# A change to a kernel

A Trainium2 kernel in raw Bass. Each change is traced through the code before it is run; then its result is given, and at the end why.

## The inputs

From the reference program:

~~~python
kernel_name = 'mk_conv_seq_d2_conv_nhwc64_3f072b'
~~~

The reference program's inputs, by name, type and shape:

~~~text
x: float32 [2, 256, 64, 64]
L0_conv_w_theta: float32 [128, 256]
L0_conv_b_theta: float32 [128]
L0_conv_w_phi: float32 [128, 256]
L0_conv_b_phi: float32 [128]
L0_conv_w_g: float32 [128, 256]
L0_conv_b_g: float32 [128]
L0_conv_w_out: float32 [256, 128]
L0_conv_b_out: float32 [256]
L1_conv_norm1_g: float32 [256]
L1_conv_norm1_b: float32 [256]
L1_conv_qkv_w: float32 [768, 256]
L1_conv_qkv_b: float32 [768]
L1_conv_rpb_table: float32 [225, 8]
L1_conv_proj_w: float32 [256, 256]
L1_conv_proj_b: float32 [256]
L1_conv_gaze_w: float32 [9, 9, 1, 256]
L1_conv_gaze_b: float32 [256]
L1_conv_norm2_g: float32 [256]
L1_conv_norm2_b: float32 [256]
L1_conv_fc1_w: float32 [1024, 256]
L1_conv_fc1_b: float32 [1024]
L1_conv_fc2_w: float32 [256, 1024]
L1_conv_fc2_b: float32 [256]
~~~

## The kernel

This version passes the check below. Parts that the changes do not touch are left out, as marked.

~~~python
from contextlib import ExitStack
import concourse.bass as bass
from concourse import mybir
F32 = mybir.dt.float32
BF16 = mybir.dt.bfloat16
ALU = mybir.AluOpType
ACT = mybir.ActivationFunctionType
X = mybir.AxisListType.X
P = 128
B, C, H, W = 2, 256, 64, 64
PIX = H * W
CH = C // 2
KT = C // P
LK = CH * H
HALF = W
CHUNK = 512
ROWS = CHUNK // W
CHUNKS = PIX // CHUNK
# ... lines 19 to 26 left out
WS = 8
NH = 8
HD = C // NH
HP = NH // 2
HID = 1024
# ... lines 32 to 37 stand in the diff
_n = 0
for _name, _w in (("b_g", 1), ("b_out", KT), ("norm1_g", KT), ("norm1_b", KT), ("qkv_b", 3 * KT), ("proj_b", KT),
                  ("gaze_b", KT), ("norm2_g", KT), ("norm2_b", KT), ("fc1_b", FT), ("fc2_b", KT)):
    VEC[_name] = _n
    _n += _w
NVEC = _n
def nonlocal_part(nc, x, wqk, bqk, wg, wout, vec, ident, x1):
    with ExitStack() as ctx:
        def sb(name, shape, dt=F32):
            return ctx.enter_context(nc.sbuf_tensor(name, shape, dt))
        def sem(name):
            return ctx.enter_context(nc.semaphore(name))
# ... lines 50 to 53 left out
        vec_sb = sb("vec_sb1", [P, NVEC])
# ... lines 55 to 74 left out
        sT = ctx.enter_context(nc.psum_tensor("sT", [P, 2, 2, 512], F32))
# ... lines 76 to 78 left out
        weights_landed = sem("weights_landed")
        x_landed = [sem("x_landed0"), sem("x_landed1")]
# ... lines 81 to 103 left out
        out_projected = sem("out_projected")
        res_landed = sem("res_landed")
        y_ready = sem("y_ready")
        y_stored = sem("y_stored")
        LOADS = 6
        block = ctx.enter_context(nc.Block())
# ... lines 110 to 146 left out
            def weigh(unit, u, buf, first=False):
                for k, low in enumerate((low_ready, low_ready2)):
                    pe.wait_ge(low, unit + 1)
                    for t in range(QT):
                        out = acc[:, t // 2, (t % 2) * VX:(t % 2 + 1) * VX]
                        cols = slice(k * GROUP + t * P, k * GROUP + (t + 1) * P)
                        nc.tensor.matmul(out, p_high[:, buf, cols], g_sb[:, 2 * u + k, :],
                                         start=first and k == 0 and t % 2 == 0, stop=False, skip_group_check=True)
                        last = nc.tensor.matmul(out[:, 0:W + 1], p_low[:, buf, cols], g_sb[:, 2 * u + k, 0:W + 1],
                                                start=False, stop=False, skip_group_check=True)
                last.then_inc(pv_done, 1)
# ... lines 158 to 268 left out
        def _(pool):
            for s in (qk_biased, split_done, g_ready, g_projected, normed, neg_ready, y_ready):
                pool.sem_inc(s, 1)
            pool.sem_inc(y_stored, 16)
            with pool.Fori(0, B * GROUPS * UNITS // 4) as i:
                for buf in range(4):
                    pool.wait_ge(high_ready, 4 * i + buf + 1)
                    nc.gpsimd.tensor_tensor(p_low[:, buf, GROUP:], probs[:, buf % 2, GROUP:], p_high[:, buf, GROUP:],
                                            ALU.subtract).then_inc(low_ready2, 1)
        @block.vector
        def _(dve):
# ... lines 280 to 300 left out
            def group(grp, g, ahead):
# ... lines 302 to 331 left out
                scale = tiles(rden[:]).to_broadcast([P, 2, 2, W])
# ... lines 333 to 353 left out
            with dve.Fori(0, B) as b:
                nc.vector.memset(q2[HALF:P, :].bitcast(F32), 0.0)
                with dve.Fori(0, CHUNKS) as c:
                    chunk = b * CHUNKS + c
                    def bias(hh):
# ... lines 359 to 382 left out
                    rows = g_sb[:, bass.ts(c, ROWS)]
                    nc.vector.scalar_tensor_tensor(rows[:, :, W + 1:VX], s_max[:, 0].rearrange("p (r w) -> p r w", w=W),
                                                   vec_sb[:, VEC["b_g"]:VEC["b_g"] + 1], rows[:, :, 0:W],
                                                   ALU.add, ALU.subtract).then_inc(g_ready, 1)
                with dve.Fori(0, MAXCH // 2) as i:
                    for k in range(2):
                        maximum(b * GROUPS * MAXCH, 2 * i + k, k)
                negate(b * GROUPS)
                write_shift(b * GROUPS, 0)
# ... lines 392 to 410 stand in the diff
        eps = sb("eps", [P, 1])
        x_in = sb("x_in", [P, 2, KT, CHUNK])
        xc = sb("xc", [P, KT, CHUNK])
        sq = sb("sq", [P, KT, CHUNK])
        std = sb("std", [P, CHUNK])
        rstd = sb("rstd", [P, CHUNK])
        xh = sb("xh", [P, KT, CHUNK])
        xn = sb("xn", [P, KT, CHUNK])
# ... lines 419 to 444 stand in the diff
        squared = sem("squared")
        var_done = sem("var_done")
        std_done = sem("std_done")
        rstd_done = sem("rstd_done")
        scaled = sem("scaled")
        xn_ready = sem("xn_ready")
# ... lines 451 to 457 stand in the diff
        amax_done = sem("amax_done")
        shifted = sem("shifted")
        exped = sem("exped")
        den_done = sem("den_done")
        rden_done = sem("rden_done2")
        att_ready = sem("att_ready")
        transposed = sem("transposed")
        attT_ready = sem("attT_ready")
# ... lines 466 to 501 stand in the diff
                sp.dma_start(x_in[:, k], x1[b].rearrange("(k p) n -> p k n", p=P)[
                    :, :, bass.ts(i, CHUNK)]).then_inc(x_landed[k], 16)
# ... lines 504 to 530 stand in the diff
                    a = att[:, p % 2].rearrange("p (g m) -> p g m", g=NH)
                    nc.gpsimd.tensor_tensor(a, a, amax[:, p % 2].unsqueeze(2).to_broadcast([P, NH, WS * WS]),
                                            ALU.subtract).then_inc(shifted, 1)
                def normalise(p):
                    pool.wait_ge(rden_done, it * PAIRS + p + 1)
# ... lines 536 to 544 left out
        def _(pe):
            def norm(n, src, landed):
                landed()
                pe.wait_ge(centered, n + 1)
                for kt in range(KT):
                    last = nc.tensor.matmul(pj[0][:], mean_w[:], src(kt), start=kt == 0, stop=kt == KT - 1)
                last.then_inc(mean_done, 1)
                pe.wait_ge(squared, n + 1)
                for kt in range(KT):
                    last = nc.tensor.matmul(pj[1][:], mean_w[:], sq[:, kt], start=kt == 0, stop=kt == KT - 1)
                last.then_inc(var_done, 1)
            def qkv(it, n):
                def project(bank, col):
                    for kt in range(KT):
                        last = nc.tensor.matmul(bank[:], qkvw_sb[:, kt, col:col + P], xn[:, kt],
                                                start=kt == 0, stop=kt == KT - 1)
                    last.then_inc(projected, 1)
                pe.wait_ge(xn_ready, n + 2)
                for ct in range(KT):
                    project(pj[ct], ct * P)
# ... lines 565 to 575 stand in the diff
                            last = nc.tensor.matmul(pj[h][:, p * C:(p + 1) * C], xn[:, kt, t:t + P],
                                                    qkvw_sb[:, kt, 2 * C:3 * C], start=kt == 0, stop=kt == KT - 1)
                    last.then_inc(projected, 1)
            def scores(wp, p):
                pe.wait_ge(att_biased, wp + 1)
# ... lines 581 to 587 left out
            def turn(wp, p):
                pe.wait_ge(att_ready, wp + 1)
                pe.wait_ge(attT_ready, wp + 1)
# ... lines 591 to 597 stand in the diff
                pe.sem_inc(weighing, 1)
                for w in range(2):
                    for h in range(NH):
# ... lines 601 to 607 stand in the diff
            pe.wait_ge(weights_landed, 16 * LOADS)
            pe.wait_ge(setup_done, 3)
            with pe.Fori(0, B) as b:
# ... lines 611 to 619 stand in the diff
                        pe.wait_ge(q_ready[1], it + 1)
                        pe.wait_ge(k_ready[1], it + 1)
                        pe.wait_ge(k_ready[0], it + 1)
                        wp = it * PAIRS
                        scores(wp, 0)
                        scores(wp + 1, 1)
                        pe.wait_ge(vt_ready, it * 2 + 4)
                        for p in range(PAIRS):
                            if p + 2 < PAIRS:
# ... lines 629 to 672 stand in the diff
            act.wait_ge(setup_done, 3)
            def norm(n, dst):
                act.wait_ge(centered, n + 2)
                nc.scalar.activation(sq[:], xc[:], ACT.Square).then_inc(squared, 1)
                act.wait_ge(var_done, n + 1)
                nc.scalar.activation(std[:], pj[1][:], ACT.Sqrt, bias=eps[:]).then_inc(std_done, 1)
                act.wait_ge(scaled, n + 2)
                dst()
            def affine(g, bias, order):
                for kt in range(KT):
                    src = xh[:, kt]
                    dst = xn[:, kt]
                    if order:
# ... lines 686 to 695 stand in the diff
                        rows = slice(32 * r, 32 * r + 32)
                        last = nc.scalar.activation(qm_head(rows, 0, r), pj[0][rows, :].rearrange(
                            "p (c t) -> p c t", c=WS), ACT.Identity, scale=SCALE, bias=qb4[rows, 0:1])
# ... lines 699 to 708 stand in the diff
                    def copy_turned(p):
                        act.wait_ge(transposed, it * PAIRS + p + 3)
                        act.wait_ge(attended, it * PAIRS + p + 1)
                        nc.scalar.copy(attT[:, p % 2], tp[p % 2][:]).then_inc(attT_ready, 1)
                    exponent(0)
                    exponent(1)
                    for p in range(PAIRS):
                        copy_turned(p)
# ... lines 717 to 748 stand in the diff
                for kt in range(KT):
                    last = nc.vector.tensor_tensor(xc[:, kt], src(kt), pj[0][:], ALU.subtract)
                last.then_inc(centered, 1)
                dve.wait_ge(std_done, n + 1)
                nc.vector.reciprocal(rstd[:], std[:]).then_inc(rstd_done, 1)
                dve.wait_ge(rstd_done, n + 1)
                dve.wait_ge(xn_ready, n + 1)
                for kt in range(KT):
                    last = nc.vector.tensor_tensor(xh[:, kt], xc[:, kt], rstd[:], ALU.mult)
                last.then_inc(scaled, 1)
            with dve.Fori(0, B) as b:
# ... lines 760 to 766 stand in the diff
                            last = nc.vector.tensor_scalar(qm_head(rows, 1, r), pj[1][rows, :].rearrange(
                                "p (c t) -> p c t", c=WS), SCALE, qb4[rows, 1:2], ALU.mult, ALU.add)
# ... lines 769 to 783 stand in the diff
                            wp = it * PAIRS + p
                            dve.wait_ge(att_scored, wp + 1)
                            dve.wait_ge(transposed, wp + 1)
# ... lines 787 to 795 left out
                        def denominators(p):
                            wp = it * PAIRS + p
# ... lines 798 to 800 left out
                            dve.wait_ge(den_done, wp + 1)
                            nc.vector.reciprocal(rden[:, p % 2], den[:, p % 2]).then_inc(rden_done, 1)
                        bias_and_max(0)
                        bias_and_max(1)
                        for p in range(PAIRS):
# ... lines 806 to 841 stand in the diff
    from concourse.bass_utils import run_bass_kernel_spmd
    a = {k: np.asarray(v) for k, v in inputs.items()}
    L0, L1 = "L0_conv_", "L1_conv_"
    def cols(v):
        return v.reshape(-1, P).T
    vec = np.concatenate([cols(v) for v in (
        a[L0 + "b_g"], a[L0 + "b_out"], a[L1 + "norm1_g"], a[L1 + "norm1_b"], a[L1 + "qkv_b"], a[L1 + "proj_b"],
        a[L1 + "gaze_b"], a[L1 + "norm2_g"], a[L1 + "norm2_b"], a[L1 + "fc1_b"], a[L1 + "fc2_b"])], axis=1)
    at = np.stack(np.meshgrid(np.arange(WS), np.arange(WS), indexing="ij")).reshape(2, -1)
# ... lines 851 to 856 stand in the diff
        "bqk": np.broadcast_to(np.concatenate([a[L0 + "b_theta"], a[L0 + "b_phi"]]), (P, 2 * CH)),
        "wg": a[L0 + "w_g"].T,
# ... lines 859 to 869 stand in the diff
    nc = bacc.Bacc("TRN2", target_bir_lowering=False, num_devices=1)
    fed, args = {}, []
# ... lines 872 to 879 left out
~~~

## The check

Each version is built for the chip and then run in the instruction-level simulator with its race detector on. The run must end, and the outputs must be finite and agree with the reference within bounds. A version can fail by a data race, a semaphore race, a deadlock, NaN or inf, wrong values, a read of memory that it has not written, or a refusal by the build. The simulator fills memory that was never written with NaN and refuses most reads of bytes that still belong to an earlier tile. The race detector takes semaphore waits and drains, with what follows from them, as order. Queue order serves between TensorE's matmuls and transposes, except in the row-tile case below; on another engine it does not order a compute instruction's write after an earlier compute instruction's read, whatever the distance. It also counts as data races, when nothing orders them, two engines on one PSUM bank and 32-partition quadrant, reads included; two matmuls from different row tiles of one tiling mode into one bank and quadrant; and two Pool instructions in which different Q7 cores both read or both write the same 16 partitions, the cores being counted from each operand's start partition. A wait on an engine's compute instruction covers its earlier compute instructions. Most reads of SBUF or PSUM bytes last written under another tensor's name are refused, padding included.

## Change 1, to the kernel above

~~~diff
--- before.py
+++ after.py
@@ -32,6 +32,10 @@
 FT = HID // P
 GK = 9
 PADW = W + GK - 1
+QC = P // 4
+GE = (GK + 1) // 2
+BANDS = 4
+LINE = 128
 EPS = 1e-5
 SCALE = 4.0
 VEC = {}
@@ -392,19 +396,15 @@
                 with dve.Fori(0, GROUPS - 1) as g:
                     group(b * GROUPS + g, g, True)
                 group(b * GROUPS + GROUPS - 1, GROUPS - 1, False)
-def swin_part(nc, x1, qkvw, bv, rpb, projw, gaze, fc1w, fc2w, vec, ident, out):
+def window_part(nc, x1, qkvw, bv, rpb, vec, ident, v_img, o_att):
     with ExitStack() as ctx:
         def sb(name, shape, dt=F32):
-            return ctx.enter_context(nc.sbuf_tensor(name, shape, dt))
+            return ctx.enter_context(nc.sbuf_tensor("window_" + name, shape, dt))
         def sem(name):
-            return ctx.enter_context(nc.semaphore(name))
+            return ctx.enter_context(nc.semaphore("window_" + name))
         qkvw_sb = sb("qkvw_sb", [P, KT, 3 * C])
         bv_sb = sb("bv_sb", [P, C])
         rpb_sb = sb("rpb_sb", [P, HP * WS * WS])
-        projw_sb = sb("projw_sb", [P, KT, C])
-        gaze_sb = sb("gaze_sb", [P, KT, GK * GK])
-        fc1w_sb = sb("fc1w_sb", [P, KT, HID])
-        fc2w_sb = sb("fc2w_sb", [P, FT, C])
         vec_sb = sb("vec_sb2", [P, NVEC])
         ident_sb = sb("ident_sb2", [P, P])
         mean_w = sb("mean_w", [P, P])
@@ -419,26 +419,21 @@
         qm = sb("qm", [P, KT, 2, W // WS, 2, WS * WS])
         qb4 = sb("qb4", [P, KT])
         k_sb = sb("k_sb", [P, KT, CHUNK])
-        vt = sb("vt", [P, 4, C])
+        vt = sb("vt", [P, 2, 4, C])
         att = sb("att", [P, 2, CHUNK])
         amax = sb("amax", [P, 2, NH])
         den = sb("den", [P, 2, NH])
         rden = sb("rden2", [P, 2, NH])
         attT = sb("attT", [P, 2, CHUNK])
-        vimg = sb("vimg", [P, KT, PADW, PADW])
-        osum = sb("osum", [P, KT, PIX])
-        x2 = sb("x2", [P, KT, CHUNK])
-        hid = sb("hid", [P, FT, CHUNK])
-        y = sb("y2", [P, KT, CHUNK])
+        o_sb = sb("o_sb", [P, 2, KT, CHUNK])
         def bank(name):
-            return ctx.enter_context(nc.psum_tensor(name, [P, 512], F32))
+            return ctx.enter_context(nc.psum_tensor("window_" + name, [P, 512], F32))
         pj = [bank("pj0"), bank("pj1")]
         sc = [bank("sc0"), bank("sc1")]
         tp = [bank("tp0"), bank("tp1")]
         ob = [bank("ob0"), bank("ob1")]
         weights_landed = sem("weights_landed2")
         setup_done = sem("setup_done")
-        padding_done = sem("padding_done")
         x_landed = [sem("xin_landed0"), sem("xin_landed1")]
         mean_done = sem("mean_done")
         centered = sem("centered")
@@ -451,7 +446,6 @@
         projected = sem("projected")
         q_ready = [sem("q_ready0"), sem("q_ready1")]
         k_ready = [sem("k_ready0"), sem("k_ready1")]
-        vi_ready = [sem("vi_ready0"), sem("vi_ready1")]
         vt_ready = sem("vt_ready")
         att_scored = sem("att_scored")
         att_biased = sem("att_biased")
@@ -466,36 +460,23 @@
         weighing = sem("weighing")
         attended = sem("attended")
         o_copied = sem("o_copied")
-        tapped = sem("tapped")
-        out_projected = sem("out_projected2")
-        x2_ready = sem("x2_ready")
-        fc1_done = sem("fc1_done")
-        hid_ready = sem("hid_ready")
-        fc2_done = sem("fc2_done")
-        y_ready = sem("y_ready2")
-        y_stored = sem("y_stored2")
-        LOADS = 9
-        NTAP = GK * GK
+        v_stored = [sem("v_stored0"), sem("v_stored1")]
+        o_stored = [sem("o_stored0"), sem("o_stored1")]
+        LOADS = 5
         PAIRS = 4
-        SLOTS = 8
+        SLOTS = 6
         def v(name, kt=0):
             return vec_sb[:, VEC[name] + kt:VEC[name] + kt + 1]
         def win(t):
             return t.rearrange("p (c r s) -> p r c s", c=W // WS, r=WS)
+        def v_col(h):
+            return (2 * (h % 4) + h // 4) * HD
         def qm_head(rows, kt, r):
             return qm[rows, kt, r // 2, :, r % 2, :]
-        def v_rows(kt, i):
-            return vimg[:, kt, GK // 2:GK // 2 + H, GK // 2:GK // 2 + W].rearrange(
-                "p (r i) (s c) -> p i c r s", i=WS, c=WS)[:, bass.ds(i, 1)].squeeze(1)
-        def o_rows(kt, i):
-            return osum[:, kt].rearrange("p (r i s c) -> p i c r s", r=WS, i=WS, s=WS)[:, bass.ds(i, 1)].squeeze(1)
         block = ctx.enter_context(nc.Block())
         @block.sync
         def _(sp):
             for dst, src in ((qkvw_sb[:], qkvw.rearrange("(k p) o -> p k o", p=P)), (bv_sb[:], bv), (rpb_sb[:], rpb),
-                             (projw_sb[:], projw.rearrange("(k p) o -> p k o", p=P)), (gaze_sb[:], gaze),
-                             (fc1w_sb[:], fc1w.rearrange("(k p) o -> p k o", p=P)),
-                             (fc2w_sb[:], fc2w.rearrange("(k p) o -> p k o", p=P)),
                              (vec_sb[:], vec), (ident_sb[:], ident)):
                 sp.dma_start(dst, src).then_inc(weights_landed, 16)
             def load(b, i, k):
@@ -504,27 +485,24 @@
             with sp.Fori(0, B) as b:
                 with sp.Fori(0, CHUNKS // 2) as i:
                     for k in range(2):
-                        sp.wait_ge(centered, b * 2 * CHUNKS + 2 * i + 1)
+                        it = b * CHUNKS + 2 * i + k
+                        sp.wait_ge(centered, it + 1)
                         load(b, 2 * i + k, k)
-                with sp.Fori(0, CHUNKS // 2) as i:
-                    for k in range(2):
-                        n = b * CHUNKS + 2 * i + k
-                        if k == 0:
-                            sp.wait_ge(x2_ready, b * CHUNKS + 2 * i + 1)
-                            sp.wait_ge(centered, (b * 2 + 1) * CHUNKS + 1)
-                            load(b, 2 * i, 0)
-                            load(b, 2 * i + 1, 1)
-                        sp.wait_ge(y_ready, n + 2)
-                        sp.dma_start(out[b].rearrange("(k p) n -> p k n", p=P)[:, :, bass.ts(2 * i + k, CHUNK)],
-                                     y[:]).then_inc(y_stored, 16)
-            sp.wait_ge(y_stored, 16 * (B * CHUNKS + 1))
+                        sp.wait_ge(vt_ready, it * 2 + 4)
+                        rows = v_img[b].rearrange("q (r i) (s c) n -> i c r s q n", i=WS, c=WS)[bass.ds(2 * i + k, 1)]
+                        for c in range(W // WS):
+                            half = slice(64 * (c % 2), 64 * (c % 2) + 64)
+                            for q in range(4):
+                                sp.dma_start(rows[0, c, :, :, q], vt[half, k, c // 2, 64 * q:64 * q + 64]).then_inc(
+                                    v_stored[k], 16)
+            for k in range(2):
+                sp.wait_ge(v_stored[k], 16 * 32 * (B * CHUNKS // 2) + 1)
+                sp.wait_ge(o_stored[k], 16 * (B * CHUNKS // 2) + 1)
         @block.gpsimd
         def _(pool):
-            for s in (centered, scaled, xn_ready, vt_ready, vt_ready, o_copied, x2_ready, y_ready, fc2_done,
-                      att_biased, att_biased, transposed, transposed, attT_ready, attT_ready, attended, attended,
-                      tapped, tapped, hid_ready, hid_ready):
+            for s in (centered, scaled, xn_ready, vt_ready, vt_ready, o_copied, att_biased, att_biased, transposed,
+                      transposed, attT_ready, attT_ready, attended, attended, *v_stored, *o_stored):
                 pool.sem_inc(s, 1)
-            pool.sem_inc(y_stored, 16)
             with pool.Fori(0, B * CHUNKS) as it:
                 def subtract(p):
                     pool.wait_ge(amax_done, it * PAIRS + p + 1)
@@ -565,11 +543,8 @@
                 for ct in range(KT):
                     pe.wait_ge(q_ready[ct], it + 1)
                     project(pj[ct], C + ct * P)
-                for ct in range(KT):
-                    pe.wait_ge(k_ready[ct], it + 1)
-                    project(pj[ct], 2 * C + ct * P)
                 for h in range(2):
-                    pe.wait_ge(vi_ready[h], it + 1)
+                    pe.wait_ge(k_ready[h], it + 1)
                     for p in range(2):
                         t = (2 * h + p) * P
                         for kt in range(KT):
@@ -591,7 +566,7 @@
                 for hp in range(HP):
                     last = nc.tensor.transpose(tp[p % 2][:, hp * P:(hp + 1) * P], att[:, p % 2, hp * P:(hp + 1) * P], ident_sb[:])
                 last.then_inc(transposed, 1)
-            def weigh(it, wp, p):
+            def weigh(it, wp, p, k):
                 pe.wait_ge(attT_ready, wp + 3)
                 if p == 0:
                     pe.wait_ge(o_copied, it + 1)
@@ -601,7 +576,7 @@
                         r = h % 4
                         col = (p * KT + h // 4) * 64
                         last = nc.tensor.matmul(ob[w][32 * r:32 * r + 32, col:col + 64],
-                                                vt[64 * w:64 * w + 64, p, h * HD:(h + 1) * HD],
+                                                vt[64 * w:64 * w + 64, k, p, v_col(h):v_col(h) + HD],
                                                 attT[64 * w:64 * w + 64, p % 2, h * 64:(h + 1) * 64],
                                                 start=True, stop=True)
                 last.then_inc(attended, 1)
@@ -611,9 +586,9 @@
                 with pe.Fori(0, CHUNKS // 2) as i:
                     for k in range(2):
                         it = b * CHUNKS + 2 * i + k
-                        n = b * 2 * CHUNKS + 2 * i + k
+                        n = it
                         def landed():
-                            pe.wait_ge(x_landed[k], 16 * (b * CHUNKS + i + 1))
+                            pe.wait_ge(x_landed[k], 16 * (b * CHUNKS // 2 + i + 1))
                             pe.wait_ge(vt_ready, it * 2 + 2)
                         norm(n, lambda kt: x_in[:, k, kt], landed)
                         qkv(it, n)
@@ -629,44 +604,8 @@
                                 scores(wp + p + 2, p + 2)
                             turn(wp + p, p)
                             if p:
-                                weigh(it, wp + p - 1, p - 1)
-                        weigh(it, wp + PAIRS - 1, PAIRS - 1)
-                with pe.Fori(0, CHUNKS // 2) as i:
-                    for k in range(2):
-                        it = b * CHUNKS + 2 * i + k
-                        n = (b * 2 + 1) * CHUNKS + 2 * i + k
-                        pe.wait_ge(tapped, (b + 1) * NTAP * KT + 2)
-                        pe.wait_ge(vt_ready, (b + 1) * CHUNKS * 2 + 2)
-                        pe.wait_ge(y_ready, it + 1)
-                        for ct in range(KT):
-                            for kt in range(KT):
-                                last = nc.tensor.matmul(pj[ct][:], projw_sb[:, kt, ct * P:(ct + 1) * P],
-                                                        o_rows(kt, 2 * i + k).rearrange("p c r s -> p r c s"), start=kt == 0,
-                                                        stop=kt == KT - 1)
-                        last.then_inc(out_projected, 1)
-                        norm(n, lambda kt: x2[:, kt], lambda: pe.wait_ge(x2_ready, it + 2))
-                        pe.wait_ge(xn_ready, n + 2)
-                        banks = sc + tp
-                        def fc1(ft):
-                            if ft >= 4:
-                                pe.wait_ge(hid_ready, it * FT + ft - 1)
-                            for kt in range(KT):
-                                last = nc.tensor.matmul(banks[ft % 4][:], fc1w_sb[:, kt, ft * P:(ft + 1) * P],
-                                                        xn[:, kt], start=kt == 0, stop=kt == KT - 1)
-                            last.then_inc(fc1_done, 1)
-                        def fc2(ft):
-                            pe.wait_ge(hid_ready, it * FT + ft + 3)
-                            for ct in range(KT):
-                                last = nc.tensor.matmul(ob[ct][:], fc2w_sb[:, ft, ct * P:(ct + 1) * P], hid[:, ft],
-                                                        start=ft == 0, stop=ft == FT - 1)
-                            if ft == FT - 1:
-                                last.then_inc(fc2_done, 1)
-                        for ft in range(FT):
-                            fc1(ft)
-                            if ft >= 2:
-                                fc2(ft - 2)
-                        fc2(FT - 2)
-                        fc2(FT - 1)
+                                weigh(it, wp + p - 1, p - 1, k)
+                        weigh(it, wp + PAIRS - 1, PAIRS - 1, k)
         @block.scalar
         def _(act):
             act.wait_ge(weights_landed, 16 * LOADS)
@@ -686,10 +625,10 @@
                         src, dst = src.rearrange("p (r c s) -> p r c s", r=WS, s=WS), win(dst)
                     last = nc.scalar.activation(dst, src, ACT.Identity, scale=v(g, kt), bias=v(bias, kt))
                 last.then_inc(xn_ready, 1)
-            with act.Fori(0, B) as b:
-                with act.Fori(0, CHUNKS) as i:
-                    it = b * CHUNKS + i
-                    n = b * 2 * CHUNKS + i
+            with act.Fori(0, B) as b, act.Fori(0, CHUNKS // 2) as i:
+                for k in range(2):
+                    it = b * CHUNKS + 2 * i + k
+                    n = it
                     norm(n, lambda: affine("norm1_g", "norm1_b", True))
                     act.wait_ge(projected, it * SLOTS + 1)
                     for r in range(4):
@@ -699,10 +638,6 @@
                     last.then_inc(q_ready[0], 1)
                     act.wait_ge(projected, it * SLOTS + 3)
                     nc.scalar.activation(k_sb[:, 0], pj[0][:], ACT.Identity, bias=v("qkv_b", 2)).then_inc(k_ready[0], 1)
-                    act.wait_ge(projected, it * SLOTS + 5)
-                    act.wait_ge(tapped, b * NTAP * KT + 2)
-                    nc.scalar.activation(v_rows(0, i), pj[0][:].rearrange("p (c r s) -> p c r s", c=WS, r=WS),
-                                         ACT.Identity, bias=v("qkv_b", 4)).then_inc(vi_ready[0], 1)
                     def exponent(p):
                         act.wait_ge(shifted, it * PAIRS + p + 1)
                         nc.scalar.activation(att[:, p % 2], att[:, p % 2], ACT.Exp).then_inc(exped, 1)
@@ -717,32 +652,25 @@
                         if p + 2 < PAIRS:
                             exponent(p + 2)
                     act.wait_ge(attended, (it + 1) * PAIRS + 2)
+                    act.wait_ge(o_stored[k], 16 * (b * CHUNKS // 2 + i) + 1)
                     for w in range(2):
                         for kt in range(KT):
                             src = ob[w][:].rearrange("p (q k r s) -> p k q r s", k=KT, r=WS, s=WS)[:, kt]
-                            dst = o_rows(kt, i).rearrange("p (q w) r s -> p w q r s", w=2)[:, w]
+                            dst = o_sb[:, k, kt].rearrange("p (r s q w) -> p w q r s", r=WS, s=WS, w=2)[:, w]
                             last = nc.scalar.activation(dst, src, ACT.Identity, bias=v("gaze_b", kt))
                     last.then_inc(o_copied, 1)
-                with act.Fori(0, CHUNKS) as i:
-                    it = b * CHUNKS + i
-                    norm((b * 2 + 1) * CHUNKS + i, lambda: affine("norm2_g", "norm2_b", False))
-                    for ft in range(FT):
-                        act.wait_ge(fc1_done, it * FT + ft + 1)
-                        if ft == 0:
-                            act.wait_ge(fc2_done, it + 1)
-                        nc.scalar.activation(hid[:, ft], (sc + tp)[ft % 4][:], ACT.Gelu,
-                                             bias=v("fc1_b", ft)).then_inc(hid_ready, 1)
+                    act.wait_ge(o_copied, it + 2)
+                    act.dma_start(o_att[b, bass.ds(2 * i + k, 1)].rearrange("a (k p) n -> p (a k) n", p=P),
+                                  o_sb[:, k]).then_inc(o_stored[k], 16)
         @block.vector
         def _(dve):
             nc.vector.memset(mean_w[:], 1.0 / C)
             nc.vector.memset(eps[:], EPS).then_inc(setup_done, 1)
             nc.vector.memset(qm[:], 0.0).then_inc(setup_done, 1)
-            nc.vector.memset(vimg[:], 0.0).then_inc(padding_done, 1)
             dve.wait_ge(weights_landed, 16 * LOADS)
             nc.vector.tensor_scalar(qb4[:], vec_sb[:, VEC["qkv_b"]:VEC["qkv_b"] + KT], SCALE, None,
                                     ALU.mult).then_inc(setup_done, 1)
             dve.wait_ge(setup_done, 3)
-            dve.wait_ge(padding_done, 1)
             def norm(n, src):
                 dve.wait_ge(mean_done, n + 1)
                 dve.wait_ge(scaled, n + 1)
@@ -760,7 +688,7 @@
                 with dve.Fori(0, CHUNKS // 2) as i:
                     for k in range(2):
                         it = b * CHUNKS + 2 * i + k
-                        norm(b * 2 * CHUNKS + 2 * i + k, lambda kt: x_in[:, k, kt])
+                        norm(it, lambda kt: x_in[:, k, kt])
                         dve.wait_ge(projected, it * SLOTS + 2)
                         for r in range(4):
                             rows = slice(32 * r, 32 * r + 32)
@@ -769,15 +697,11 @@
                         last.then_inc(q_ready[1], 1)
                         dve.wait_ge(projected, it * SLOTS + 4)
                         nc.vector.tensor_scalar(k_sb[:, 1], pj[1][:], v("qkv_b", 3), None, ALU.add).then_inc(k_ready[1], 1)
-                        dve.wait_ge(projected, it * SLOTS + 6)
-                        dve.wait_ge(tapped, b * NTAP * KT + 2)
-                        nc.vector.tensor_scalar(v_rows(1, 2 * i + k), pj[1][:].rearrange(
-                            "p (c r s) -> p c r s", c=WS, r=WS), v("qkv_b", 5), None, ALU.add).then_inc(vi_ready[1], 1)
+                        dve.wait_ge(v_stored[k], 16 * 32 * (b * CHUNKS // 2 + i) + 1)
                         for h in range(2):
-                            dve.wait_ge(projected, it * SLOTS + 7 + h)
-                            if h == 0:
-                                dve.wait_ge(attended, it * PAIRS + 2)
-                            nc.vector.tensor_tensor(vt[:, 2 * h:2 * h + 2], pj[h][:].rearrange("p (q c) -> p q c", q=2),
+                            dve.wait_ge(projected, it * SLOTS + 5 + h)
+                            nc.vector.tensor_tensor(vt[:, k, 2 * h:2 * h + 2],
+                                                    pj[h][:].rearrange("p (q c) -> p q c", q=2),
                                                     bv_sb[:].unsqueeze(1).to_broadcast([P, 2, C]),
                                                     ALU.add).then_inc(vt_ready, 1)
                         def bias_and_max(p):
@@ -806,36 +730,329 @@
                             denominators(p)
                             if p + 2 < PAIRS:
                                 bias_and_max(p + 2)
-                with dve.Fori(0, GK) as dh:
-                    with dve.Fori(0, GK) as dw:
+def conv_part(nc, v_img, taps, gz):
+    with ExitStack() as ctx:
+        def sb(name, shape, dt=F32):
+            return ctx.enter_context(nc.sbuf_tensor("conv_" + name, shape, dt))
+        def sem(name):
+            return ctx.enter_context(nc.semaphore("conv_" + name))
+        v_sb = sb("v_sb", [P, 2, B, PADW, 2 * QC])
+        band = sb("band", [P, BANDS, KT, 4, GE, H])
+        v_ch = sb("v_ch", [P, 2, KT, 4, B, PADW])
+        conv = [ctx.enter_context(nc.psum_tensor(f"conv{k}", [P, 4, B * W], F32)) for k in range(2)]
+        padding_done = sem("padding_done")
+        v_landed = [sem("v_landed0"), sem("v_landed1")]
+        band_landed = [sem(f"band_landed{k}") for k in range(BANDS)]
+        v_split = sem("v_split")
+        convolving = sem("convolving")
+        convolved = sem("convolved")
+        gz_copied = sem("gz_copied")
+        PERQ = QC // 4
+        GROUPS8 = 4 * PERQ
+        block = ctx.enter_context(nc.Block())
+        @block.sync
+        def _(sp):
+            with sp.Fori(0, GROUPS8 // BANDS) as t:
+                for s in range(BANDS):
+                    sp.wait_ge(convolved, t * BANDS + s + 1)
+                    for kt in range(KT):
+                        for half in range(2):
+                            line = taps[bass.ds(kt * P + (t * BANDS + s) * 4, 1), half, 0:1]
+                            src = bass.AP(tensor=line.tensor, offset=line.offset,
+                                          ap=[[1, H], [2 * LINE, 4 * GE], [1, H]])
+                            sp.dma_start(band[64 * half:64 * half + 64, s, kt].rearrange("p c e h -> p (c e) h"),
+                                         src).then_inc(band_landed[s], 16)
+        @block.gpsimd
+        def _(pool):
+            for s, n in ((convolved, BANDS), (gz_copied, 2)):
+                pool.sem_inc(s, n)
+            for k in range(2):
+                nc.gpsimd.memset(v_sb[:, k], 0.0).then_inc(padding_done, 1)
+        @block.scalar
+        def _(act):
+            def load(q):
+                for b in range(B):
+                    for half in range(2):
+                        at = GK // 2 - half
+                        act.dma_start(v_sb[64 * half:64 * half + 64, q % 2, b, at:at + W],
+                                      v_img[b, q]).then_inc(v_landed[q % 2], 16)
+            act.wait_ge(padding_done, 2)
+            load(0)
+            load(1)
+            for q in range(4):
+                act.wait_ge(v_landed[q % 2], 64 * (q // 2 + 1))
+                with act.Fori(0, PERQ // 2) as j:
+                    for s in range(2):
+                        act.wait_ge(convolved, q * PERQ + 2 * j + s + BANDS - 1)
                         for kt in range(KT):
-                            tap = (b * NTAP + dh * GK + dw) * KT + kt
-                            dve.wait_ge(o_copied, (b + 1) * CHUNKS + 1)
-                            dve.wait_ge(tapped, tap + 1)
-                            o = osum[:, kt].rearrange("p (r w) -> p r w", w=W)
-                            nc.vector.scalar_tensor_tensor(o, vimg[:, kt, bass.ds(dh, H), bass.ds(dw, W)],
-                                                           gaze_sb[:, kt, bass.ds(dh * GK + dw, 1)], o,
-                                                           ALU.mult, ALU.add).then_inc(tapped, 1)
+                            src = v_sb[:, q % 2, :, :, kt * QC:(kt + 1) * QC].rearrange("p b w c -> p c (b w)")
+                            last = nc.scalar.activation(v_ch[:, s, kt].rearrange("p c b w -> p c (b w)"),
+                                                        src[:, bass.ds(8 * j + 4 * s, 4)], ACT.Identity)
+                        last.then_inc(v_split, 1)
+                if q + 2 < 4:
+                    act.wait_ge(v_split, (q + 1) * PERQ)
+                    load(q + 2)
+        @block.tensor
+        def _(pe):
+            with pe.Fori(0, GROUPS8 // BANDS) as t:
+                for s in range(BANDS):
+                    n = t * BANDS + s
+                    pe.wait_ge(band_landed[s], 64 * t + 64)
+                    pe.wait_ge(v_split, n + 1)
+                    pe.wait_ge(gz_copied, n + 1)
+                    pe.sem_inc(convolving, 1)
+                    for c in range(4):
+                        for kt in range(KT):
+                            for e in range(GE):
+                                last = nc.tensor.matmul(conv[s % 2][64 * kt:64 * kt + 64, c],
+                                                        band[:, s, kt, c, e], v_ch[:, s % 2, kt, c, :, 2 * e:2 * e + W],
+                                                        start=e == 0, stop=e == GE - 1)
+                    last.then_inc(convolved, 1)
+        @block.vector
+        def _(dve):
+            with dve.Fori(0, GROUPS8 // 2) as j:
+                for s in range(2):
+                    dve.wait_ge(convolved, 2 * j + s + 1 + BANDS)
+                    nc.vector.tensor_copy(gz[:, bass.ds(8 * j + 4 * s, 4)], conv[s][:]).then_inc(gz_copied, 1)
+def turn_part(nc, gz, o_att, flip, osum):
+    with ExitStack() as ctx:
+        flip_sb = ctx.enter_context(nc.sbuf_tensor("flip_sb", [P, P], F32))
+        turned = [ctx.enter_context(nc.psum_tensor(f"turned{k}", [P, 4, KT, H], F32)) for k in range(4)]
+        flip_landed = ctx.enter_context(nc.semaphore("flip_landed"))
+        o_landed = ctx.enter_context(nc.semaphore("o_landed"))
+        turned_done = ctx.enter_context(nc.semaphore("turned_done"))
+        added = ctx.enter_context(nc.semaphore("added"))
+        N = B * W // 4
+        block = ctx.enter_context(nc.Block())
+        @block.sync
+        def _(sp):
+            sp.dma_start(flip_sb[:], flip).then_inc(flip_landed, 16)
+            for b in range(B):
+                for kt in range(KT):
+                    sp.dma_start(osum[:, b, kt].rearrange("p (i n) -> p i n", i=CHUNKS),
+                                 o_att[b, :, kt * P:(kt + 1) * P].rearrange("i p n -> p i n")).then_inc(o_landed, 16)
+        @block.tensor
+        def _(pe):
+            pe.wait_ge(flip_landed, 16)
+            for n in range(N):
+                if n >= 4:
+                    pe.wait_ge(added, n - 3)
+                for j in range(4):
+                    last = nc.tensor.matmul(turned[n % 4][:, j].rearrange("p k h -> p (k h)"), gz[:, :, 4 * n + j],
+                                            flip_sb[:], start=True, stop=True)
+                last.then_inc(turned_done, 1)
+        @block.vector
+        def _(dve):
+            dve.wait_ge(o_landed, 16 * B * KT)
+            for n in range(N):
+                b, w = divmod(4 * n, W)
+                dve.wait_ge(turned_done, n + 1)
+                for kt in range(KT):
+                    o = osum[:, b, kt].rearrange("p (i r w) -> p w r i", i=WS, r=WS)[:, w:w + 4]
+                    last = nc.vector.tensor_tensor(o, turned[n % 4][:, :, kt].rearrange("p w (r i) -> p w r i", i=WS),
+                                                   o, ALU.add)
+                last.then_inc(added, 1)
+def mlp_part(nc, x1, osum, projw, fc1w, fc2w, vec, out):
+    with ExitStack() as ctx:
+        def sb(name, shape, dt=F32):
+            return ctx.enter_context(nc.sbuf_tensor("mlp_" + name, shape, dt))
+        def sem(name):
+            return ctx.enter_context(nc.semaphore("mlp_" + name))
+        projw_sb = sb("projw_sb", [P, KT, C])
+        fc1w_sb = sb("fc1w_sb", [P, KT, HID])
+        fc2w_sb = sb("fc2w_sb", [P, FT, C])
+        vec_sb = sb("vec_sb2", [P, NVEC])
+        mean_w = sb("mean_w", [P, P])
+        eps = sb("eps", [P, 1])
+        x_in = sb("x_in", [P, 2, KT, CHUNK])
+        xc = sb("xc", [P, KT, CHUNK])
+        sq = sb("sq", [P, KT, CHUNK])
+        std = sb("std", [P, CHUNK])
+        rstd = sb("rstd", [P, CHUNK])
+        xh = sb("xh", [P, KT, CHUNK])
+        xn = sb("xn", [P, KT, CHUNK])
+        x2 = sb("x2", [P, KT, CHUNK])
+        hid = sb("hid", [P, FT, CHUNK])
+        y = sb("y2", [P, KT, CHUNK])
+        def bank(name):
+            return ctx.enter_context(nc.psum_tensor("mlp_" + name, [P, 512], F32))
+        pj = [bank("pj0"), bank("pj1")]
+        sc = [bank("sc0"), bank("sc1")]
+        tp = [bank("tp0"), bank("tp1")]
+        ob = [bank("ob0"), bank("ob1")]
+        weights_landed = sem("weights_landed2")
+        setup_done = sem("setup_done")
+        x_landed = [sem("xin_landed0"), sem("xin_landed1")]
+        mean_done = sem("mean_done")
+        centered = sem("centered")
+        squared = sem("squared")
+        var_done = sem("var_done")
+        std_done = sem("std_done")
+        rstd_done = sem("rstd_done")
+        scaled = sem("scaled")
+        xn_ready = sem("xn_ready")
+        out_projected = sem("out_projected2")
+        x2_ready = sem("x2_ready")
+        fc1_done = sem("fc1_done")
+        hid_ready = sem("hid_ready")
+        fc2_done = sem("fc2_done")
+        y_ready = sem("y_ready2")
+        y_stored = sem("y_stored2")
+        LOADS = 4
+        def v(name, kt=0):
+            return vec_sb[:, VEC[name] + kt:VEC[name] + kt + 1]
+        def o_rows(b, kt, i):
+            return osum[:, b, kt].rearrange("p (i r s c) -> p i r c s", i=CHUNKS, r=WS, s=WS)[
+                :, bass.ds(i, 1)].squeeze(1)
+        block = ctx.enter_context(nc.Block())
+        @block.sync
+        def _(sp):
+            for dst, src in ((projw_sb[:], projw.rearrange("(k p) o -> p k o", p=P)),
+                             (fc1w_sb[:], fc1w.rearrange("(k p) o -> p k o", p=P)),
+                             (fc2w_sb[:], fc2w.rearrange("(k p) o -> p k o", p=P)),
+                             (vec_sb[:], vec)):
+                sp.dma_start(dst, src).then_inc(weights_landed, 16)
+            def load(b, i, k):
+                sp.dma_start(x_in[:, k], x1[b].rearrange("(k p) n -> p k n", p=P)[
+                    :, :, bass.ts(i, CHUNK)]).then_inc(x_landed[k], 16)
+            with sp.Fori(0, B) as b:
+                with sp.Fori(0, CHUNKS // 2) as i:
+                    for k in range(2):
+                        n = b * CHUNKS + 2 * i + k
+                        if k == 0:
+                            sp.wait_ge(x2_ready, n + 1)
+                            load(b, 2 * i, 0)
+                            load(b, 2 * i + 1, 1)
+                        sp.wait_ge(y_ready, n + 2)
+                        sp.dma_start(out[b].rearrange("(k p) n -> p k n", p=P)[:, :, bass.ts(2 * i + k, CHUNK)],
+                                     y[:]).then_inc(y_stored, 16)
+            sp.wait_ge(y_stored, 16 * (B * CHUNKS + 1))
+        @block.gpsimd
+        def _(pool):
+            for s in (centered, scaled, xn_ready, x2_ready, y_ready, fc2_done, hid_ready, hid_ready):
+                pool.sem_inc(s, 1)
+            pool.sem_inc(y_stored, 16)
+        @block.tensor
+        def _(pe):
+            def norm(n, src, landed):
+                landed()
+                pe.wait_ge(centered, n + 1)
+                for kt in range(KT):
+                    last = nc.tensor.matmul(pj[0][:], mean_w[:], src(kt), start=kt == 0, stop=kt == KT - 1)
+                last.then_inc(mean_done, 1)
+                pe.wait_ge(squared, n + 1)
+                for kt in range(KT):
+                    last = nc.tensor.matmul(pj[1][:], mean_w[:], sq[:, kt], start=kt == 0, stop=kt == KT - 1)
+                last.then_inc(var_done, 1)
+            pe.wait_ge(weights_landed, 16 * LOADS)
+            pe.wait_ge(setup_done, 1)
+            for b in range(B):
+                with pe.Fori(0, CHUNKS // 2) as i:
+                    for k in range(2):
+                        it = b * CHUNKS + 2 * i + k
+                        pe.wait_ge(y_ready, it + 1)
+                        for ct in range(KT):
+                            for kt in range(KT):
+                                last = nc.tensor.matmul(pj[ct][:], projw_sb[:, kt, ct * P:(ct + 1) * P],
+                                                        o_rows(b, kt, 2 * i + k), start=kt == 0,
+                                                        stop=kt == KT - 1)
+                        last.then_inc(out_projected, 1)
+                        norm(it, lambda kt: x2[:, kt], lambda: pe.wait_ge(x2_ready, it + 2))
+                        pe.wait_ge(xn_ready, it + 2)
+                        banks = sc + tp
+                        def fc1(ft):
+                            if ft >= 4:
+                                pe.wait_ge(hid_ready, it * FT + ft - 1)
+                            for kt in range(KT):
+                                last = nc.tensor.matmul(banks[ft % 4][:], fc1w_sb[:, kt, ft * P:(ft + 1) * P],
+                                                        xn[:, kt], start=kt == 0, stop=kt == KT - 1)
+                            last.then_inc(fc1_done, 1)
+                        def fc2(ft):
+                            pe.wait_ge(hid_ready, it * FT + ft + 3)
+                            for ct in range(KT):
+                                last = nc.tensor.matmul(ob[ct][:], fc2w_sb[:, ft, ct * P:(ct + 1) * P], hid[:, ft],
+                                                        start=ft == 0, stop=ft == FT - 1)
+                            if ft == FT - 1:
+                                last.then_inc(fc2_done, 1)
+                        for ft in range(FT):
+                            fc1(ft)
+                            if ft >= 2:
+                                fc2(ft - 2)
+                        fc2(FT - 2)
+                        fc2(FT - 1)
+        @block.scalar
+        def _(act):
+            act.wait_ge(weights_landed, 16 * LOADS)
+            act.wait_ge(setup_done, 1)
+            def norm(n, dst):
+                act.wait_ge(centered, n + 2)
+                nc.scalar.activation(sq[:], xc[:], ACT.Square).then_inc(squared, 1)
+                act.wait_ge(var_done, n + 1)
+                nc.scalar.activation(std[:], pj[1][:], ACT.Sqrt, bias=eps[:]).then_inc(std_done, 1)
+                act.wait_ge(scaled, n + 2)
+                dst()
+            def affine():
+                for kt in range(KT):
+                    last = nc.scalar.activation(xn[:, kt], xh[:, kt], ACT.Identity, scale=v("norm2_g", kt),
+                                                bias=v("norm2_b", kt))
+                last.then_inc(xn_ready, 1)
+            with act.Fori(0, B) as b:
+                with act.Fori(0, CHUNKS) as i:
+                    it = b * CHUNKS + i
+                    norm(it, affine)
+                    for ft in range(FT):
+                        act.wait_ge(fc1_done, it * FT + ft + 1)
+                        if ft == 0:
+                            act.wait_ge(fc2_done, it + 1)
+                        nc.scalar.activation(hid[:, ft], (sc + tp)[ft % 4][:], ACT.Gelu,
+                                             bias=v("fc1_b", ft)).then_inc(hid_ready, 1)
+        @block.vector
+        def _(dve):
+            nc.vector.memset(mean_w[:], 1.0 / C)
+            nc.vector.memset(eps[:], EPS).then_inc(setup_done, 1)
+            dve.wait_ge(weights_landed, 16 * LOADS)
+            def norm(n, src):
+                dve.wait_ge(mean_done, n + 1)
+                dve.wait_ge(scaled, n + 1)
+                for kt in range(KT):
+                    last = nc.vector.tensor_tensor(xc[:, kt], src(kt), pj[0][:], ALU.subtract)
+                last.then_inc(centered, 1)
+                dve.wait_ge(std_done, n + 1)
+                nc.vector.reciprocal(rstd[:], std[:]).then_inc(rstd_done, 1)
+                dve.wait_ge(rstd_done, n + 1)
+                dve.wait_ge(xn_ready, n + 1)
+                for kt in range(KT):
+                    last = nc.vector.tensor_tensor(xh[:, kt], xc[:, kt], rstd[:], ALU.mult)
+                last.then_inc(scaled, 1)
+            with dve.Fori(0, B) as b:
                 with dve.Fori(0, CHUNKS // 2) as i:
                     for k in range(2):
                         it = b * CHUNKS + 2 * i + k
                         dve.wait_ge(out_projected, it + 1)
-                        dve.wait_ge(x_landed[k], 16 * (b * CHUNKS + CHUNKS // 2 + i + 1))
+                        dve.wait_ge(x_landed[k], 16 * (b * CHUNKS // 2 + i + 1))
                         for ct in range(KT):
                             last = nc.vector.scalar_tensor_tensor(x2[:, ct], pj[ct][:], v("proj_b", ct), x_in[:, k, ct],
                                                                   ALU.add, ALU.add)
                         last.then_inc(x2_ready, 1)
-                        norm((b * 2 + 1) * CHUNKS + 2 * i + k, lambda kt: x2[:, kt])
+                        norm(it, lambda kt: x2[:, kt])
                         dve.wait_ge(fc2_done, it + 2)
                         dve.wait_ge(y_stored, 16 * it + 16)
                         for ct in range(KT):
                             last = nc.vector.scalar_tensor_tensor(y[:, ct], ob[ct][:], v("fc2_b", ct), x2[:, ct],
                                                                   ALU.add, ALU.add)
                         last.then_inc(y_ready, 1)
-def program(nc, x, wqk, bqk, wg, wout, vec, ident, qkvw, bv, rpb, projw, gaze, fc1w, fc2w, out):
+def program(nc, x, wqk, bqk, wg, wout, vec, ident, qkvw, bv, rpb, projw, taps, flip, fc1w, fc2w, out):
     x1 = nc.dram_tensor("x1_scratch", (B, C, PIX), F32).ap()
     nonlocal_part(nc, x, wqk, bqk, wg, wout, vec, ident, x1)
-    swin_part(nc, x1, qkvw, bv, rpb, projw, gaze, fc1w, fc2w, vec, ident, out)
+    v_img = nc.dram_tensor("v_scratch", (B, 4, H, W, 2 * QC), F32).ap()
+    o_att = nc.dram_tensor("o_scratch", (B, CHUNKS, C, CHUNK), F32).ap()
+    window_part(nc, x1, qkvw, bv, rpb, vec, ident, v_img, o_att)
+    with ExitStack() as ctx:
+        gz = ctx.enter_context(nc.sbuf_tensor("gz", [P, P, B * W], F32))
+        conv_part(nc, v_img, taps, gz)
+        osum = ctx.enter_context(nc.sbuf_tensor("osum", [P, B, KT, PIX], F32))
+        turn_part(nc, gz, o_att, flip, osum)
+        mlp_part(nc, x1, osum, projw, fc1w, fc2w, vec, out)
 def kernel(**inputs):
     import numpy as np
     import concourse.bacc as bacc
@@ -851,6 +1068,10 @@
     off = at[:, :, None] - at[:, None, :] + WS - 1
     rpb = a[L1 + "rpb_table"][off[0] * (2 * WS - 1) + off[1]]
     rpb = rpb.reshape(WS * WS, WS * WS, HP, 2).transpose(3, 0, 2, 1).reshape(P, HP * WS * WS)
+    v_order = np.arange(C).reshape(2, 4, HD).transpose(1, 0, 2).ravel()
+    taps = np.zeros((C, 2 * GE, LINE), np.float32)
+    taps[:, :GK, H - GK // 2 - 1:H + GK // 2] = a[L1 + "gaze_w"][:, :, 0].transpose(2, 1, 0)
+    flip = np.kron(np.eye(KT, dtype=np.float32), np.eye(H, dtype=np.float32)[::-1])
     arrays = {
         "x": a["x"].reshape(B, C, PIX),
         "wqk": np.concatenate([a[L0 + "w_theta"], a[L0 + "w_phi"]]).T,
@@ -859,11 +1080,12 @@
         "wout": a[L0 + "w_out"].T,
         "vec": vec,
         "ident": np.eye(P, dtype=np.float32),
-        "qkvw": a[L1 + "qkv_w"].T,
-        "bv": np.broadcast_to(a[L1 + "qkv_b"][2 * C:], (P, C)),
+        "qkvw": np.concatenate([a[L1 + "qkv_w"][:2 * C], a[L1 + "qkv_w"][2 * C:][v_order]]).T,
+        "bv": np.broadcast_to(a[L1 + "qkv_b"][2 * C:][v_order], (P, C)),
         "rpb": rpb,
         "projw": a[L1 + "proj_w"].T,
-        "gaze": a[L1 + "gaze_w"].reshape(GK * GK, KT, P).transpose(2, 1, 0),
+        "taps": taps,
+        "flip": flip,
         "fc1w": a[L1 + "fc1_w"].T,
         "fc2w": a[L1 + "fc2_w"].T,
     }
~~~

### Trace

1. The hunks, in order.
 - Constants: QC=32, GE=5, BANDS=4, LINE=128.
 - `swin_part` becomes `window_part`. vt gains a slot axis k, o_sb is added, vimg and osum go, SLOTS is 6, LOADS is 5.
 - sync stores vt to v_img (32 DMAs per chunk), act stores o_sb to o_att, and new v_stored and o_stored semaphores appear.
 - PE drops the V image projections, `weigh` reads `vt[..., k, p, v_col(h)...]`, and the tap loop goes.
 - `conv_part`: v_sb, band, v_ch, two conv banks, gz.
 - `turn_part`: flip_sb, four turned banks, osum.
 - `mlp_part`: the old second half under new names.
 - Host: v_order, taps, flip.

2. Projection slots. PE now issues q, q, k, k, v, v. Act waits it*6+1 and +3; vector waits +2, +4 and `it * SLOTS + 5 + h`. PE writes V into pj[h] after `k_ready[h], it + 1`, so the K reader of that bank has finished. The next chunk's mean matmul waits `vt_ready, it * 2 + 2` with preset 2. Counts match.

3. Does losing `attended` before the vt write expose `weigh`? Vector writes slot k for chunk it after `projected >= 6it+5`. That increment comes from a PE matmul issued after all weighs of it-1, and a wait covers earlier instructions of that engine. The other reader is the store DMA: `v_stored[k] >= 512*(4b+i)+1`, preset 1, 32*16=512 per chunk. At it=0 it needs 1; at it=2, 513; at it=8 (b=1, i=0), 2049, after four chunks per slot. The final wait is 4097. Each new batch of stores is issued only after vt_ready, hence after that wait, so no later increment can fill the count.

4. Can sync stall? Its order is load(0), wait vt_ready 4, stores, load(1). Chunk 0 needs only x_in[0]. load(1) waits centered 2, supplied by chunk 0. For it=2, centered 3 means chunk 1 is centred, past x_in[0]'s last use in chunk 0. `x_landed[k]` at 16*(4b+i+1) matches four loads per slot and batch.

5. Store addresses. Token order in xn is (c r s), so vt partition 64*(c%2)+8r+s of pair c//2 is window c. The target `rows[0, c, :, :, q]` is [8,8,64] at row 8r+i, column 8s+c, as the removed v_rows placed it. The source is [64,64], the same 4096 elements in the same order; merging r and s is impossible, since r steps 32768 and s 512. The shapes differ in rank only. Nothing printed shows the builder refusing that, so it stays a residual risk.

6. Channel order. v_order position 64a+32b+d holds channel 128b+32a+d; head 4b+a starts at (2a+b)*32, exactly `v_col`. Weights and bv use the same order. Quarter q then holds channels kt*128+32q+d at n=32kt+d, matching `kt * QC`.

7. o_sb: act waits o_stored[k] at 16*(4b+i)+1 before rewriting, then `o_copied, it + 2` (preset 1) before its own DMA. Layout is (r, s, c) with c=2q+w. Sync's last wait covers 8 stores per slot.

8. Conv counts, group n=0, 2, 31.
 - Pool presets convolved by 4 in one increment.
 - Sync rewrites band[s] at n+1: at n=4 it needs 5, group 0 finished.
 - Act rewrites v_ch[s] at n+3: at n=2 it needs 5, group 0 finished; at n=31, 34, which is 30 groups, so group 29 is done.
 - PE waits band_landed 64(t+1) (four DMAs), v_split n+1, gz_copied n+1 (preset 2): at n=2 it needs 3, copy 0 finished.
 - Vector waits n+5. At n=31 this is 36, all 32 groups.
 - load(q+2) waits v_split 8(q+1), so every reader of that slot has finished; v_landed is 64 per load.
 The two Pool memsets of v_sb touch different slots, and act waits for both before loading.

9. Conv arithmetic. taps[ch, dw, 59+dh]; channel pitch 1280 = 5*256, so one 20-count dim covers (c, e). band[64half+p, h] = taps[2e+half, p+h], maximum index 126. Nonzero when p = 59+dh-h, and image row r+dh-4=p gives r=63-h: flipped rows. Columns: start `at = GK // 2 - half` makes 2e+w read v[w+dw-4], last index 71 of 72. dw=9 has zero taps. Pads of v_sb are memset, and v_ch copies all 72 columns, so nothing unwritten is read. Group n covers channels 4n in both band and v_ch: 32q+8j+4s.

10. Does `start=e == 0` clear a partial sum? The Trainium skill's PSUM page says it clears bits over the bank and written quadrants, not data. Each five-matmul group completes before the next opens in that half, so finished columns keep their data. All matmuls use K=128, one row tile; copies read the other bank.

11. The band source takes `offset=line.offset` from a slice by `bass.ds` of a loop value. If that offset carries the register expression it is right; the printed lines do not show otherwise.

12. turn_part: the stationary operand gz[:, :, 4n+j] gives partition = channel; flip maps kt*64+63-h to kt*64+h. PE reuses bank n%4 after added n-3. osum is loaded by four DMAs and `o_landed` at 64 precedes the adds. Position i*512+r*64+w is row 8r+i, agreeing with o_att and with mlp's o_rows. One PSUM input per add.

13. mlp counts: x2_ready n+1 frees both x_in slots; y_ready it+1 frees pj and ob; hid_ready preset 2 makes ft-1 mean bank ft-4 was read; fc2_done it+1 guards hid; y_stored 16*it+16 guards y. setup_done is 1, LOADS 4 against four loads.

14. Space. conv: 65536+73728+40960+9216 = 189440 bytes. mlp with gz and osum: 131072 + about 72320 = 203392, about 9.4 KiB below the roughly 208 KiB that the Trainium skill's SBUF page calls usable. PSUM: 2, 4 and 8 banks.

15. No fault was established. The riskiest access is the vector rewrite of vt[:, k] against 32 stores and two-chunk-old weighs, closed by `dve.wait_ge(v_stored[k], ...)` and the projected wait. Remaining doubt is the rank of the store DMA and the hand-built band source. A pass is forecast.

Verdict before the run: it passes the check (chance of passing: 77 in 100).

### Result

The version failed with a semaphore race.

~~~text
SemaphoreRace: Activation (I-4568) increments semaphore 195:mlp_hid_ready from 3 to 4 and is not ordered after PE (I-4190)'s wait for it >= 3, which can be met by Pool (I-4136) (incremented it to 1), Pool (I-4137) (incremented it to 2) and also by Pool (I-4136) (incremented it to 1) and this update: on hardware the wait may pass after either.
~~~

## Trying a fix

In `mlp_part`, Pool's I-4136 and I-4137 are the two `hid_ready` presets. PE's wait for 3 is `fc2(0)`: both presets plus Activation's increment for `ft == 0`. I-4568 is the one for `ft == 1`. Its `fc1_done` precedes that PE wait, so nothing orders it after the wait. At `ft == 0` Activation waits `fc2_done` for 1, but Pool posts that preset before the `hid_ready` ones. One preset plus two Activation increments also makes 3. Before the split, Activation's `shifted` waits, on Pool work after all presets, supplied the order; the new list in `mlp_part` lost it. A repair must put both presets ahead of every Activation `hid_ready` increment. Posting them first lets the existing waits do so. The printed presets of `window_part` and `conv_part` are already ordered.

~~~diff
--- before.py
+++ after.py
@@ -930,5 +930,5 @@
         @block.gpsimd
         def _(pool):
-            for s in (centered, scaled, xn_ready, x2_ready, y_ready, fc2_done, hid_ready, hid_ready):
+            for s in (hid_ready, hid_ready, centered, scaled, xn_ready, x2_ready, y_ready, fc2_done):
                 pool.sem_inc(s, 1)
             pool.sem_inc(y_stored, 16)
~~~

Activation's waits on `centered` for 2 and `fc2_done` for 1 now cover both `hid_ready` presets. Its own increments follow one another, so a later one is ordered after all that PE's wait counts. Counts and space are unchanged. The other presets of `mlp_part` are each waited on before the first counted increment by another engine. The remaining risk is a fault later in `mlp_part`, or wrong values from the convolution layout, which this failure may have hidden. Chance of passing: 85 in 100.

The patched version passed the check.

The run confirms that posting both `hid_ready` presets first ends the reported race and that no other printed fault stops the check; the patched version was not run on a chip. It is a cure by real order, with no wait added. "A repair must put both presets ahead" is too strong: an increment ordered after PE's wait would also be safe.

## Why change 1 failed

The rule is the race detector's: an increment that a wait did not count, and that could stand in for one that it counted, has to be ordered after that wait, or after the increments that it counted. Pool's own order, with Activation's waits on `centered` and `fc2_done`, now gives the second.

By the code's arithmetic the chip was not harmed. Pool gives at most 2, so any value v includes at least v - 2 Gelus, and a late preset only delays PE. The patch therefore mends the order that the check asks for, not a wrong value.

The trace in hindsight. Step 13 fell short. Its "hid_ready preset 2 makes ft-1 mean bank ft-4 was read" is right as arithmetic, but the step never asked which other increments could fill the count. Step 3 asked that question of `v_stored`; no step asked it of `hid_ready`, where Pool's presets are mixed with the Activation engine's increments.

The printed code shows what to look for. In the new `mlp_part`, Pool's block ends after its `sem_inc` calls. In the failing version its only later increment, `y_stored`, is awaited by the vector engine after `fc2_done`, too late for the first Gelus.

`x2_ready` and `y_ready` survive the same test, since at each wait the vector engine's increment that could stand in for the preset depends on work issued after that wait. Step 15's forecast of a pass was false for that reason. Its doubts, store rank and band source, were not the fault: the patched version leaves both unchanged.

To carry over. When a kernel is split into blocks, check each preset semaphore whose producer can make an increment that a wait does not count before that wait has passed: find the wait that orders the presets before that increment, and see whether it moved to another block.
